# Interleaving of the last attention group's drain with the first half of the MLP

A Trainium2 kernel in Tile, reviewed for correctness before it was run.

## The reference

~~~python
import numpy as np
import jax
import jax.numpy as jnp
def _softmax(x, axis=-1):
    return jax.nn.softmax(x, axis=axis)
def _gelu(x):
    return jax.nn.gelu(x, approximate=True)
def _silu(x):
    return jax.nn.silu(x)
def _sigmoid(x):
    return jax.nn.sigmoid(x)
def _layernorm(x, axis=-1, eps=1e-05):
    m = jnp.mean(x, axis=axis, keepdims=True)
    v = jnp.var(x, axis=axis, keepdims=True)
    return (x - m) / jnp.sqrt(v + eps)
def _scatter_add(tgt, idx, src, axis=0):
    return tgt.at[idx].add(src)
def _segment_sum(src, seg, n):
    return jax.ops.segment_sum(src, seg, n)
kernel_name = 'mk_xattn_seq_d2_seqx_r4_f3f353'
def setup_inputs(seed: int=0):
    np.random.seed(seed)
    _w = jnp.asarray
    def _rec_inputs():
        import jax
        import jax.numpy as jnp
        _rk = jax.random.key(seed)
        x = -0.000125 + 0.9999 * jax.random.normal(jax.random.fold_in(_rk, 1), (8, 100, 512), jnp.float32)
        _lenS = 100 - jax.random.randint(jax.random.fold_in(_rk, 7), (8,), 0, max(1, 100 // 4) + 1, jnp.int32)
        _lenS2 = 361 - jax.random.randint(jax.random.fold_in(_rk, 8), (8,), 0, max(1, 361 // 4) + 1, jnp.int32)
        _ctx_2048P = jax.random.normal(jax.random.fold_in(_rk, 11), (8, 16, 512), jnp.float32)
        _ctx_2048c = jax.random.dirichlet(jax.random.fold_in(_rk, 511), 0.3 * jnp.ones((16,), jnp.float32), (8, 361))
        _ctx_2048t = jnp.einsum('bsk,bkd->bsd', _ctx_2048c, _ctx_2048P)
        _ctx_2048t = _ctx_2048t * jax.lax.rsqrt(jnp.mean(jnp.square(_ctx_2048t)) + 1e-12) * 0.953939
        ctx_2048 = -0.00401388 + 1.00018 * (_ctx_2048t + 0.3 * jax.random.normal(jax.random.fold_in(_rk, 611), (8, 361, 512), jnp.float32))
        return (x, ctx_2048)
    x, ctx_2048 = _rec_inputs()
    def _L0_xattn_setup():
        import jax, jax.numpy as jnp
        import numpy as np
        H = 512
        B, L, S = (4, 1024, 10)
        key = jax.random.key(seed)
        k1, k2, k3, k4, k5, k6 = jax.random.split(key, 6)
        scale = 1.0 / np.sqrt(H)
        return {'h_english': jax.random.normal(k1, (B, L, H), dtype=jnp.float32), 'h_lojban': jax.random.normal(k2, (B, S, H), dtype=jnp.float32), 'w_q': jax.random.normal(k3, (H, H), dtype=jnp.float32) * scale, 'w_k': jax.random.normal(k4, (H, H), dtype=jnp.float32) * scale, 'w_v': jax.random.normal(k5, (H, H), dtype=jnp.float32) * scale, 'w_o': jax.random.normal(k6, (H, H), dtype=jnp.float32) * scale, 'alpha': jnp.float32(0.1)}
    _L0_xattn_all = _L0_xattn_setup()
    _L0_xattn_in = {k: v for k, v in _L0_xattn_all.items() if k in ('w_q', 'w_k', 'w_v', 'w_o', 'alpha')}
    del _L0_xattn_all
    def _L1_xattn_setup():
        import jax, jax.numpy as jnp
        import numpy as np
        B, Q, S1, S2 = (4, 64, 512, 512)
        D, H, K, F = (512, 16, 128, 2048)
        LN_EPS = 1e-05
        def _layer_norm(x, scale, offset):
            mu = jnp.mean(x, axis=-1, keepdims=True)
            var = jnp.var(x, axis=-1, keepdims=True)
            return (x - mu) * jax.lax.rsqrt(var + LN_EPS) * scale + offset
        def _cross_attention(q_in, kv_in, wq, bq, wk, bk, wv, bv, wo, bo, bias_k, bias_v):
            b, q_len, _ = q_in.shape
            t = kv_in.shape[1]
            qh = (q_in @ wq + bq).reshape(b, q_len, H, K)
            kh = (kv_in @ wk + bk).reshape(b, t, H, K)
            vh = (kv_in @ wv + bv).reshape(b, t, H, K)
            kh = jnp.concatenate([kh, jnp.broadcast_to(bias_k, (b, 1, H, K))], axis=1)
            vh = jnp.concatenate([vh, jnp.broadcast_to(bias_v, (b, 1, H, K))], axis=1)
            scale = jnp.sqrt(jnp.asarray(K, q_in.dtype))
            logits = jnp.einsum('bqhk,bthk->bhqt', qh, kh) / scale
            weights = jax.nn.softmax(logits, axis=-1)
            ctx = jnp.einsum('bhqt,bthk->bqhk', weights, vh).reshape(b, q_len, H * K)
            return ctx @ wo + bo
        def _forward(x, xf_1, xf_2, ln1_scale, ln1_offset, wq1, bq1, wk1, bk1, wv1, bv1, wo1, bo1, bias_k1, bias_v1, ln2_scale, ln2_offset, wq2, bq2, wk2, bk2, wv2, bv2, wo2, bo2, bias_k2, bias_v2, ln_mlp_scale, ln_mlp_offset, w_fc1, b_fc1, w_fc2, b_fc2):
            res = x
            h = _layer_norm(x, ln1_scale, ln1_offset)
            x = res + _cross_attention(h, xf_1, wq1, bq1, wk1, bk1, wv1, bv1, wo1, bo1, bias_k1, bias_v1)
            res = x
            h = _layer_norm(x, ln2_scale, ln2_offset)
            x = res + _cross_attention(h, xf_2, wq2, bq2, wk2, bk2, wv2, bv2, wo2, bo2, bias_k2, bias_v2)
            h = _layer_norm(x, ln_mlp_scale, ln_mlp_offset)
            h = jax.nn.gelu(h @ w_fc1 + b_fc1, approximate=False) @ w_fc2 + b_fc2
            return x + h
        key = jax.random.key(seed)
        ks = iter(jax.random.split(key, 64))
        def rn(shape, s=0.02):
            return jax.random.normal(next(ks), shape, jnp.float32) * s
        inp = {'x': rn((B, Q, D), 1.0), 'xf_1': rn((B, S1, D), 1.0), 'xf_2': rn((B, S2, D), 1.0)}
        for i in (1, 2):
            inp[f'ln{i}_scale'] = jnp.ones((D,), jnp.float32)
            inp[f'ln{i}_offset'] = jnp.zeros((D,), jnp.float32)
            inp[f'wq{i}'] = rn((D, H * K))
            inp[f'bq{i}'] = jnp.zeros((H * K,), jnp.float32)
            inp[f'wk{i}'] = rn((D, H * K))
            inp[f'bk{i}'] = jnp.zeros((H * K,), jnp.float32)
            inp[f'wv{i}'] = rn((D, H * K))
            inp[f'bv{i}'] = jnp.zeros((H * K,), jnp.float32)
            inp[f'wo{i}'] = rn((H * K, D))
            inp[f'bo{i}'] = jnp.zeros((D,), jnp.float32)
            inp[f'bias_k{i}'] = rn((1, 1, H, K))
            inp[f'bias_v{i}'] = rn((1, 1, H, K))
        inp['ln_mlp_scale'] = jnp.ones((D,), jnp.float32)
        inp['ln_mlp_offset'] = jnp.zeros((D,), jnp.float32)
        inp['w_fc1'] = rn((D, F))
        inp['b_fc1'] = jnp.zeros((F,), jnp.float32)
        inp['w_fc2'] = rn((F, D))
        inp['b_fc2'] = jnp.zeros((D,), jnp.float32)
        return inp
    _L1_xattn_all = _L1_xattn_setup()
    _L1_xattn_in = {k: v for k, v in _L1_xattn_all.items() if k in ('ln1_scale', 'ln1_offset', 'wq1', 'bq1', 'wk1', 'bk1', 'wv1', 'bv1', 'wo1', 'bo1', 'bias_k1', 'bias_v1', 'ln2_scale', 'ln2_offset', 'wq2', 'bq2', 'wk2', 'bk2', 'wv2', 'bv2', 'wo2', 'bo2', 'bias_k2', 'bias_v2', 'ln_mlp_scale', 'ln_mlp_offset', 'w_fc1', 'b_fc1', 'w_fc2', 'b_fc2')}
    del _L1_xattn_all
    return {'x': x, 'ctx_2048': ctx_2048, 'L0_xattn_w_q': _L0_xattn_in['w_q'], 'L0_xattn_w_k': _L0_xattn_in['w_k'], 'L0_xattn_w_v': _L0_xattn_in['w_v'], 'L0_xattn_w_o': _L0_xattn_in['w_o'], 'L0_xattn_alpha': _L0_xattn_in['alpha'], 'L1_xattn_ln1_scale': _L1_xattn_in['ln1_scale'], 'L1_xattn_ln1_offset': _L1_xattn_in['ln1_offset'], 'L1_xattn_wq1': _L1_xattn_in['wq1'], 'L1_xattn_bq1': _L1_xattn_in['bq1'], 'L1_xattn_wk1': _L1_xattn_in['wk1'], 'L1_xattn_bk1': _L1_xattn_in['bk1'], 'L1_xattn_wv1': _L1_xattn_in['wv1'], 'L1_xattn_bv1': _L1_xattn_in['bv1'], 'L1_xattn_wo1': _L1_xattn_in['wo1'], 'L1_xattn_bo1': _L1_xattn_in['bo1'], 'L1_xattn_bias_k1': _L1_xattn_in['bias_k1'], 'L1_xattn_bias_v1': _L1_xattn_in['bias_v1'], 'L1_xattn_ln2_scale': _L1_xattn_in['ln2_scale'], 'L1_xattn_ln2_offset': _L1_xattn_in['ln2_offset'], 'L1_xattn_wq2': _L1_xattn_in['wq2'], 'L1_xattn_bq2': _L1_xattn_in['bq2'], 'L1_xattn_wk2': _L1_xattn_in['wk2'], 'L1_xattn_bk2': _L1_xattn_in['bk2'], 'L1_xattn_wv2': _L1_xattn_in['wv2'], 'L1_xattn_bv2': _L1_xattn_in['bv2'], 'L1_xattn_wo2': _L1_xattn_in['wo2'], 'L1_xattn_bo2': _L1_xattn_in['bo2'], 'L1_xattn_bias_k2': _L1_xattn_in['bias_k2'], 'L1_xattn_bias_v2': _L1_xattn_in['bias_v2'], 'L1_xattn_ln_mlp_scale': _L1_xattn_in['ln_mlp_scale'], 'L1_xattn_ln_mlp_offset': _L1_xattn_in['ln_mlp_offset'], 'L1_xattn_w_fc1': _L1_xattn_in['w_fc1'], 'L1_xattn_b_fc1': _L1_xattn_in['b_fc1'], 'L1_xattn_w_fc2': _L1_xattn_in['w_fc2'], 'L1_xattn_b_fc2': _L1_xattn_in['b_fc2']}
def reference(x, ctx_2048, L0_xattn_w_q, L0_xattn_w_k, L0_xattn_w_v, L0_xattn_w_o, L0_xattn_alpha, L1_xattn_ln1_scale, L1_xattn_ln1_offset, L1_xattn_wq1, L1_xattn_bq1, L1_xattn_wk1, L1_xattn_bk1, L1_xattn_wv1, L1_xattn_bv1, L1_xattn_wo1, L1_xattn_bo1, L1_xattn_bias_k1, L1_xattn_bias_v1, L1_xattn_ln2_scale, L1_xattn_ln2_offset, L1_xattn_wq2, L1_xattn_bq2, L1_xattn_wk2, L1_xattn_bk2, L1_xattn_wv2, L1_xattn_bv2, L1_xattn_wo2, L1_xattn_bo2, L1_xattn_bias_k2, L1_xattn_bias_v2, L1_xattn_ln_mlp_scale, L1_xattn_ln_mlp_offset, L1_xattn_w_fc1, L1_xattn_b_fc1, L1_xattn_w_fc2, L1_xattn_b_fc2):
    import jax
    import jax.numpy as jnp
    def _L0_xattn_ref(h_english, h_lojban, w_q, w_k, w_v, w_o, alpha):
        import jax, jax.numpy as jnp
        import numpy as np
        H = 512
        B, L, S = (4, 1024, 10)
        h = h_english.shape[-1]
        q = jnp.einsum('blh,oh->blo', h_english, w_q)
        k = jnp.einsum('bsh,oh->bso', h_lojban, w_k)
        v = jnp.einsum('bsh,oh->bso', h_lojban, w_v)
        scores = jnp.einsum('blh,bsh->bls', q, k) / jnp.sqrt(jnp.float32(h))
        probs = jax.nn.softmax(scores, axis=-1)
        context = jnp.einsum('bls,bsh->blh', probs, v)
        delta = jnp.einsum('blh,oh->blo', context, w_o)
        return h_english + alpha * delta
    def _L1_xattn_ref(x, xf_1, xf_2, ln1_scale, ln1_offset, wq1, bq1, wk1, bk1, wv1, bv1, wo1, bo1, bias_k1, bias_v1, ln2_scale, ln2_offset, wq2, bq2, wk2, bk2, wv2, bv2, wo2, bo2, bias_k2, bias_v2, ln_mlp_scale, ln_mlp_offset, w_fc1, b_fc1, w_fc2, b_fc2):
        import jax, jax.numpy as jnp
        import numpy as np
        B, Q, S1, S2 = (4, 64, 512, 512)
        D, H, K, F = (512, 16, 128, 2048)
        LN_EPS = 1e-05
        def _layer_norm(x, scale, offset):
            mu = jnp.mean(x, axis=-1, keepdims=True)
            var = jnp.var(x, axis=-1, keepdims=True)
            return (x - mu) * jax.lax.rsqrt(var + LN_EPS) * scale + offset
        def _cross_attention(q_in, kv_in, wq, bq, wk, bk, wv, bv, wo, bo, bias_k, bias_v):
            b, q_len, _ = q_in.shape
            t = kv_in.shape[1]
            qh = (q_in @ wq + bq).reshape(b, q_len, H, K)
            kh = (kv_in @ wk + bk).reshape(b, t, H, K)
            vh = (kv_in @ wv + bv).reshape(b, t, H, K)
            kh = jnp.concatenate([kh, jnp.broadcast_to(bias_k, (b, 1, H, K))], axis=1)
            vh = jnp.concatenate([vh, jnp.broadcast_to(bias_v, (b, 1, H, K))], axis=1)
            scale = jnp.sqrt(jnp.asarray(K, q_in.dtype))
            logits = jnp.einsum('bqhk,bthk->bhqt', qh, kh) / scale
            weights = jax.nn.softmax(logits, axis=-1)
            ctx = jnp.einsum('bhqt,bthk->bqhk', weights, vh).reshape(b, q_len, H * K)
            return ctx @ wo + bo
        def _forward(x, xf_1, xf_2, ln1_scale, ln1_offset, wq1, bq1, wk1, bk1, wv1, bv1, wo1, bo1, bias_k1, bias_v1, ln2_scale, ln2_offset, wq2, bq2, wk2, bk2, wv2, bv2, wo2, bo2, bias_k2, bias_v2, ln_mlp_scale, ln_mlp_offset, w_fc1, b_fc1, w_fc2, b_fc2):
            res = x
            h = _layer_norm(x, ln1_scale, ln1_offset)
            x = res + _cross_attention(h, xf_1, wq1, bq1, wk1, bk1, wv1, bv1, wo1, bo1, bias_k1, bias_v1)
            res = x
            h = _layer_norm(x, ln2_scale, ln2_offset)
            x = res + _cross_attention(h, xf_2, wq2, bq2, wk2, bk2, wv2, bv2, wo2, bo2, bias_k2, bias_v2)
            h = _layer_norm(x, ln_mlp_scale, ln_mlp_offset)
            h = jax.nn.gelu(h @ w_fc1 + b_fc1, approximate=False) @ w_fc2 + b_fc2
            return x + h
        return _forward(x, xf_1, xf_2, ln1_scale, ln1_offset, wq1, bq1, wk1, bk1, wv1, bv1, wo1, bo1, bias_k1, bias_v1, ln2_scale, ln2_offset, wq2, bq2, wk2, bk2, wv2, bv2, wo2, bo2, bias_k2, bias_v2, ln_mlp_scale, ln_mlp_offset, w_fc1, b_fc1, w_fc2, b_fc2)
    x = _L0_xattn_ref(x, ctx_2048, L0_xattn_w_q, L0_xattn_w_k, L0_xattn_w_v, L0_xattn_w_o, L0_xattn_alpha)
    x = _L1_xattn_ref(x, ctx_2048, ctx_2048, L1_xattn_ln1_scale, L1_xattn_ln1_offset, L1_xattn_wq1, L1_xattn_bq1, L1_xattn_wk1, L1_xattn_bk1, L1_xattn_wv1, L1_xattn_bv1, L1_xattn_wo1, L1_xattn_bo1, L1_xattn_bias_k1, L1_xattn_bias_v1, L1_xattn_ln2_scale, L1_xattn_ln2_offset, L1_xattn_wq2, L1_xattn_bq2, L1_xattn_wk2, L1_xattn_bk2, L1_xattn_wv2, L1_xattn_bv2, L1_xattn_wo2, L1_xattn_bo2, L1_xattn_bias_k2, L1_xattn_bias_v2, L1_xattn_ln_mlp_scale, L1_xattn_ln_mlp_offset, L1_xattn_w_fc1, L1_xattn_b_fc1, L1_xattn_w_fc2, L1_xattn_b_fc2)
    return x
_drawn_inputs = setup_inputs
def setup_inputs(seed=0):
    import zlib
    import numpy as np
    out = dict(_drawn_inputs(seed))
    spreads = {'L1_xattn_ln1_scale': (1.0, 0.6),
     'L1_xattn_ln1_offset': (0.0, 0.8),
     'L1_xattn_bq1': (0.0, 0.8),
     'L1_xattn_bk1': (0.0, 2.0),
     'L1_xattn_bv1': (0.0, 0.1),
     'L1_xattn_bo1': (0.0, 0.1),
     'L1_xattn_ln2_scale': (1.0, 0.6),
     'L1_xattn_ln2_offset': (0.0, 0.8),
     'L1_xattn_bq2': (0.0, 0.8),
     'L1_xattn_bk2': (0.0, 2.0),
     'L1_xattn_bv2': (0.0, 0.1),
     'L1_xattn_bo2': (0.0, 0.1),
     'L1_xattn_ln_mlp_scale': (1.0, 0.2),
     'L1_xattn_ln_mlp_offset': (0.0, 0.349),
     'L1_xattn_b_fc1': (0.0, 0.1),
     'L1_xattn_b_fc2': (0.0, 0.1)}
    factors = {'L0_xattn_w_q': 2.946,
     'L0_xattn_w_k': 3.037,
     'L1_xattn_wq1': 3.904,
     'L1_xattn_wk1': 3.82,
     'L1_xattn_bias_k1': 64.0,
     'L1_xattn_bias_v1': 64.0,
     'L1_xattn_wq2': 3.895,
     'L1_xattn_wk2': 3.818,
     'L1_xattn_bias_k2': 64.0,
     'L1_xattn_bias_v2': 64.0}
    for name, (base, spread) in spreads.items():
        noise = np.random.default_rng([zlib.crc32(name.encode()), seed]).standard_normal(out[name].shape)
        drawn = base * np.exp(spread * noise) if base else spread * noise
        out[name] = jnp.asarray(drawn.astype(out[name].dtype))
    for name, factor in factors.items():
        out[name] = (out[name] * factor).astype(out[name].dtype)
    return out
~~~

## The kernel before

This version deadlocked:

~~~text
DeadlockException: Deadlock detected!
Tile g_0_8_11229 (needed by I-11235, InstActivation from kernel.py::523) is waiting for a slot of tag 'o' of pool 'o' (bufs=2); all of that tag's slots are held by g_0_0_11141, oT_1_3_10548.
Tile wo_1_3_1_1_11272 (needed by I-11273, InstDMACopy from kernel.py::103) is waiting for a slot of tag 'w' of pool 'w' (bufs=6); all of that tag's slots are held by f1_0_5_10770, f1_0_6_11159, f1_0_7_11219, wo_1_3_0_0_11178, wo_1_3_0_1_11195, wo_1_3_1_0_11250.
Tile po_1_3_14_11260 (needed by I-11261, InstMatmult from kernel.py::483) is waiting for a slot of tag 'ps_mm' of pool 'ps_mm' (bufs=3); all of that tag's slots are held by pg_0_10_11252, pg_0_8_11230, pg_0_9_11244.
If the tiles on a line above must be live at the same time, raise bufs= for their tag or give some of them another tag.
  line 644, in kernel: with tile.TileContext(nc) as tc:
~~~

~~~python
import math
from contextlib import ExitStack
import concourse.bass as bass
import concourse.tile as tile
from concourse import mybir
from concourse.masks import make_identity
from concourse._compat import with_exitstack
F32 = mybir.dt.float32
AF = mybir.ActivationFunctionType
ALU = mybir.AluOpType
AX = mybir.AxisListType
PSUM = bass.MemoryType.PSUM
DRAM = bass.MemoryType.DRAM
B, L, S, D = 8, 100, 361, 512
H, K, F = 16, 128, 2048
P = 128
DT = D // P
S1 = S + 1
TS = S - 2 * P
QB = 2
NQ = QB * L
R = H * L
NG = 4
TILES = ((0, 1, 2), (3, 4, 5), (6, 7, 8), (9, 10, 11, 12))
ROWS = ((0, 384), (384, 768), (768, 1152), (1152, 1600))
WHOLE = ((0, 1, 2), (3, 4, 5, 6), (7, 8, 9, 10), (11, 12, 13, 14, 15))
GWIDTH = 448
LN_EPS = 1e-5
W_SLOTS, V_SLOTS, C_SLOTS, P_SLOTS = 6, 2, 3, 5
class Ring:
    def __init__(self, pool, shape, tag, slots, fill):
        self.pool, self.shape, self.tag, self.slots, self.fill = pool, shape, tag, slots, fill
        self.order, self.left, self.tiles, self.next = [], {}, {}, 0
    def plan(self, key):
        if key not in self.left:
            self.order.append(key)
            self.left[key] = 0
        self.left[key] += 1
    def issue(self):
        while self.next < len(self.order):
            if self.next >= self.slots and self.left[self.order[self.next - self.slots]]:
                return
            key = self.order[self.next]
            name = "_".join(map(str, key))
            self.tiles[key] = self.pool.tile(self.shape, F32, tag=self.tag, name=name)
            self.fill(key, self.tiles[key])
            self.next += 1
    def used(self, key):
        self.left[key] -= 1
        if not self.left[key]:
            del self.tiles[key]
@with_exitstack
def two_cross_attentions(ctx: ExitStack, tc: tile.TileContext, a: dict, out: bass.AP):
    nc = tc.nc
    const = ctx.enter_context(tc.tile_pool(name="const", bufs=1))
    wpool = ctx.enter_context(tc.tile_pool(name="w", bufs=W_SLOTS))
    vpool = ctx.enter_context(tc.tile_pool(name="v", bufs=V_SLOTS))
    cpool = ctx.enter_context(tc.tile_pool(name="c", bufs=C_SLOTS))
    opool = ctx.enter_context(tc.tile_pool(name="o", bufs=2))
    work = ctx.enter_context(tc.tile_pool(name="work", bufs=2))
    small = ctx.enter_context(tc.tile_pool(name="small", bufs=6))
    dram = ctx.enter_context(tc.tile_pool(name="scratch", bufs=1, space=DRAM))
    ps_s = ctx.enter_context(tc.tile_pool(name="ps_s", bufs=3, space=PSUM))
    ps_t = ctx.enter_context(tc.tile_pool(name="ps_t", bufs=2, space=PSUM))
    ps_mm = ctx.enter_context(tc.tile_pool(name="ps_mm", bufs=3, space=PSUM))
    def psum(pool, shape, name):
        return pool.tile(shape, F32, tag=pool.name, name=name)
    cTd = [dram.tile([P, DT * S], F32, tag=f"cTd{b}", name=f"cTd{b}") for b in range(B)]
    wkd = {}
    for l in range(2):
        for p in range(H // 2):
            wkd[l, p] = dram.tile([P, 2 * D], F32, tag=f"wkd{l}_{p}", name=f"wkd{l}_{p}")
    sbd, pbd = {}, {}
    for l in range(2):
        for b in range(B):
            sbd[l, b] = dram.tile([1, R], F32, tag=f"sbd{l}_{b}", name=f"sbd{l}_{b}")
            pbd[l, b] = dram.tile([1, R], F32, tag=f"pbd{l}_{b}", name=f"pbd{l}_{b}")
    def rows_of(ap):
        return ap.rearrange("(c p) n -> p c n", p=P)
    def fill_w(key, t):
        kind = key[0]
        if kind in ("wq", "wqe", "wkr", "wv"):
            l, p = key[1], key[-1]
            name = {"wq": "wq", "wqe": "wq", "wkr": "wk", "wv": "wv"}[kind]
            src = rows_of(a[f"L1_xattn_{name}{l + 1}"][:, p * 2 * K : (p + 1) * 2 * K])
        elif kind == "wkT":
            if key[2] == 0:
                return
            nc.sync.dma_start(out=t, in_=wkd[key[1], key[3]])
            return
        elif kind == "wo":
            l, _, c, half = key[1:]
            src = a[f"L1_xattn_wo{l + 1}"][half * 1024 : (half + 1) * 1024, c * P : (c + 1) * P]
            src = src.rearrange("(h p) n -> p h n", p=P)
        elif kind == "f1":
            src = rows_of(a["L1_xattn_w_fc1"][:, key[2] * 256 : (key[2] + 1) * 256])
        elif kind == "f2":
            c, half = key[2:]
            src = a["L1_xattn_w_fc2"][half * 1024 : (half + 1) * 1024, c * P : (c + 1) * P]
            src = src.rearrange("(h p) n -> p h n", p=P)
        else:
            return
        nc.sync.dma_start(out=t.rearrange("p (c n) -> p c n", c=src.shape[1]), in_=src)
    def fill_ctx(key, t):
        src = a["ctx_2048"][key[2]]
        nc.sync.dma_start(out=t[:, :2, :], in_=src[: 2 * P].rearrange("(c p) n -> p c n", p=P))
        nc.sync.dma_start(out=t[:TS, 2, :], in_=src[2 * P :])
    def fill_cT(key, t):
        if key[1] >= 0:
            nc.sync.dma_start(out=t.rearrange("p c s -> p (c s)"), in_=cTd[key[2]])
    rings = {
        "w": Ring(wpool, [P, 1024], "w", W_SLOTS, fill_w),
        "v": Ring(vpool, [P, 1024], "v", V_SLOTS, fill_w),
        "ctx": Ring(cpool, [P, 3, D], "ctx", C_SLOTS, fill_ctx),
        "cT": Ring(cpool, [P, DT, S], "cT", C_SLOTS, fill_cT),
    }
    def w4(key):
        return rings["w"].tiles[key].rearrange("p (c n) -> p c n", c=DT)
    def w8(key):
        return rings["w"].tiles[key].rearrange("p (h n) -> p h n", h=8)
    def w2(key):
        return rings["w"].tiles[key].rearrange("p (h n) -> p h n", h=2)
    units = []
    def unit(fn, *keys):
        return fn, keys
    def emit():
        for _, keys in units:
            for ring, key in keys:
                rings[ring].plan(key)
        for ring in rings.values():
            ring.issue()
        for fn, keys in units:
            fn()
            for ring, key in keys:
                rings[ring].used(key)
                rings[ring].issue()
    Z = const.tile([P, DT, QB, R], F32, tag="Z", name="Z")
    zf = Z.rearrange("p c b r -> p (c b r)")
    def carve(i):
        return zf[:, i * 2048 : (i + 1) * 2048].rearrange("p (c n) -> p c n", c=DT)
    wq0, wk0, wqk, wv0, wo0, woT = (carve(i) for i in range(6))
    wvo = carve(0)
    nc.sync.dma_start(out=wq0, in_=rows_of(a["L0_xattn_w_q"]))
    nc.sync.dma_start(out=wk0, in_=rows_of(a["L0_xattn_w_k"]))
    xs = []
    for b in range(B):
        xb = const.tile([L, D], F32, tag=f"x{b}", name=f"x{b}")
        nc.scalar.dma_start(out=xb, in_=a["x"][b])
        xs.append(xb)
    ident = const.tile([P, P], F32, tag="ident", name="ident")
    make_identity(nc, ident)
    alpha = const.tile([P, 1], F32, tag="alpha", name="alpha")
    nc.gpsimd.dma_start(out=alpha, in_=a["L0_xattn_alpha"].partition_broadcast(P))
    VA = ("bq1", "bk1", "bias_k1", "bv1", "bias_v1", "b_fc1")
    VC = ("bq2", "bk2", "bias_k2", "bv2", "bias_v2")
    VB = ("ln1_scale", "ln1_offset", "ln2_scale", "ln2_offset", "ln_mlp_scale", "ln_mlp_offset")
    VB += ("bo1", "bo2", "b_fc2")
    def rows_tile(names, n, i):
        t = zf[: len(names) * n, 12288 + i * P : 12288 + (i + 1) * P]
        for i, v in enumerate(names):
            v = a["L1_xattn_" + v]
            v = v.rearrange("o t h k -> (o t h) k") if len(v.shape) == 4 else v.rearrange("(h k) -> h k", k=P)
            nc.gpsimd.dma_start(out=t[i * n : (i + 1) * n, :], in_=v)
        return t
    rows_a = rows_tile(VA, H, 0)
    rows_c = rows_tile(VC, H, 1)
    rows_b = rows_tile(VB, DT, 2)
    vecs = const.tile([P, len(VA) + len(VC), H], F32, tag="vecs", name="vecs")
    vec_b = const.tile([P, len(VB), DT], F32, tag="vec_b", name="vec_b")
    vec = {v: vecs[:, i, :] for i, v in enumerate(VA + VC)}
    dv = const.tile([P, 2, H], F32, tag="dv", name="dv")
    dq = const.tile([P, 2, H], F32, tag="dq", name="dq")
    ones = const.tile([P, 1], F32, tag="ones", name="ones")
    nc.gpsimd.memset(ones, 1.0)
    E = const.tile([P, 2, DT, H], F32, tag="E", name="E")
    e0 = const.tile([H, 2], F32, tag="e0", name="e0")
    half = const.tile([L, 1], F32, tag="half", name="half")
    nc.gpsimd.memset(half, -0.5)
    mv = const.tile([L, B, 2], F32, tag="mv", name="mv")
    rstd = const.tile([L, B], F32, tag="rstd", name="rstd")
    ps_ = [const.tile([P, 3 * P], F32, tag=f"p{i}", name=f"p{i}") for i in range(P_SLOTS)]
    for t in ps_:
        nc.gpsimd.memset(t[:, S1:], 0.0)
    def vectors():
        for names, t, n, dst in (
            (VA, rows_a, H, vecs[:, : len(VA), :]),
            (VC, rows_c, H, vecs[:, len(VA) :, :]),
            (VB, rows_b, DT, vec_b),
        ):
            m = len(names) * n
            pv = psum(ps_mm, [P, m], "pv")
            nc.tensor.transpose(pv, t, ident[:m, :m])
            nc.vector.tensor_copy(dst.rearrange("p n h -> p (n h)"), pv)
        for l in range(2):
            n = l + 1
            nc.vector.tensor_tensor(dv[:, l, :], vec[f"bias_v{n}"], vec[f"bv{n}"], ALU.subtract)
            nc.vector.tensor_tensor(dq[:, l, :], vec[f"bias_k{n}"], vec[f"bk{n}"], ALU.subtract)
            nc.vector.tensor_tensor(dq[:, l, :], dq[:, l, :], vec[f"bq{n}"], ALU.mult)
            pe = psum(ps_mm, [H, 1], f"pe{l}")
            nc.tensor.matmul(pe, dq[:, l, :], ones, start=True, stop=True)
            nc.vector.tensor_scalar(e0[:, l : l + 1], pe, 1.0 / math.sqrt(K), None, ALU.mult)
    count = [0]
    evacs = [0]
    def evacuate(dst, src):
        evacs[0] += 1
        if evacs[0] % 2:
            nc.vector.tensor_copy(dst, src)
        else:
            nc.scalar.copy(dst, src)
    def bias_score(i, rows, nsb):
        nc.gpsimd.tensor_copy(ps_[i % P_SLOTS][:rows, S:S1], nsb)
    def exps(i, sc, rows, n, nsb):
        p = ps_[i % P_SLOTS]
        nm = small.tile([P, 1], F32, tag="nm", name=f"nm_{i}")
        den = small.tile([P, 1], F32, tag="den", name=f"den_{i}")
        nc.vector.tensor_scalar(
            p[:rows, :S], sc[:rows, :S], -1.0, nsb, ALU.mult, ALU.min, accum_out=nm[:rows]
        )
        nc.scalar.activation(
            p[:rows, :n], p[:rows, :n], AF.Exp, bias=nm[:rows], scale=-1.0, accum_out=den[:rows]
        )
        return den
    def normalise(i, den, rows, n):
        p = ps_[i % P_SLOTS]
        rden = small.tile([P, 1], F32, tag="rden", name=f"rden_{i}")
        nc.vector.reciprocal(rden[:rows], den[:rows])
        nc.gpsimd.tensor_scalar(p[:rows, :n], p[:rows, :n], rden[:rows], 1.0, ALU.mult, ALU.mult)
    def transposed(i, rows, dst):
        p = ps_[i % P_SLOTS]
        pt = psum(ps_t, [P, 3, P], f"ppt_{i}")
        for k in range(3):
            nc.tensor.transpose(pt[:, k, :rows], p[:rows, k * P : (k + 1) * P], ident[:rows, :rows])
        evacuate(dst, pt[:, :, :rows])
    def ln_stats(b):
        st = small.tile([L, 6], F32, tag="stats", name=f"stats_{b}")
        nc.vector.bn_stats(st, xs[b])
        nc.vector.bn_aggr(mv[:, b, :], st)
        var = small.tile([L, 1], F32, tag="var", name=f"var_{b}")
        nc.vector.tensor_scalar(var, mv[:, b, 1:2], LN_EPS, None, ALU.add)
        nc.gpsimd.tensor_tensor(rstd[:, b : b + 1], var, half, ALU.pow)
    xT = opool.tile([P, DT, B * L], F32, tag="o", name="xT")
    qT0 = opool.tile([P, DT, B * L], F32, tag="o", name="qT0")
    def first():
        nc.sync.dma_start(out=wv0, in_=rows_of(a["L0_xattn_w_v"]))
        nc.sync.dma_start(out=wo0, in_=rows_of(a["L0_xattn_w_o"]))
        for m in range(DT):
            ps = psum(ps_mm, [P, D], f"pqk_{m}")
            for c in range(DT):
                nc.tensor.matmul(
                    ps, wq0[:, c, m * P : (m + 1) * P], wk0[:, c, :], start=(c == 0), stop=(c == DT - 1)
                )
            nc.scalar.mul(wqk[:, m, :], ps, 1.0 / math.sqrt(D))
        for c in range(DT):
            for hf in range(2):
                pt = psum(ps_t, [P, 4 * L], f"px_{c}_{hf}")
                for n in range(4):
                    nc.tensor.transpose(
                        pt[:, n * L : (n + 1) * L], xs[4 * hf + n][:, c * P : (c + 1) * P], ident[:L, :L]
                    )
                nc.vector.tensor_copy(xT[:, c, hf * 4 * L : (hf + 1) * 4 * L], pt)
        vectors()
        for m in range(DT):
            for hf in range(2):
                cols = slice(hf * 4 * L, (hf + 1) * 4 * L)
                ps = psum(ps_mm, [P, 4 * L], f"pq0_{m}_{hf}")
                for c in range(DT):
                    nc.tensor.matmul(
                        ps, wqk[:, c, m * P : (m + 1) * P], xT[:, c, cols], start=(c == 0), stop=(c == DT - 1)
                    )
                nc.vector.tensor_copy(qT0[:, m, cols], ps)
        for c in range(DT):
            ps = psum(ps_mm, [P, D], f"pwoT_{c}")
            for r in range(DT):
                nc.tensor.transpose(ps[:, r * P : (r + 1) * P], wo0[:, r, c * P : (c + 1) * P], ident)
            nc.scalar.copy(woT[:, c, :], ps)
        for m in range(DT):
            ps = psum(ps_mm, [P, D], f"pvo_{m}")
            for c in range(DT):
                nc.tensor.matmul(
                    ps, wv0[:, c, m * P : (m + 1) * P], woT[:, c, :], start=(c == 0), stop=(c == DT - 1)
                )
            nc.scalar.copy(wvo[:, m, :], ps)
    def ctx_transposed(b):
        ct, cx = rings["cT"].tiles["cT", -1, b], rings["ctx"].tiles["ctx", -1, b]
        for c in range(DT):
            ps = psum(ps_mm, [P, S], f"pcT_{b}_{c}")
            for t in range(3):
                w = TS if t == 2 else P
                nc.tensor.transpose(ps[:, t * P : t * P + w], cx[:w, t, c * P : (c + 1) * P], ident[:w, :w])
            evacuate(ct[:, c, :], ps)
        nc.sync.dma_start(out=cTd[b], in_=ct.rearrange("p c s -> p (c s)"))
    den0 = {}
    def l0_scores(b):
        i = count[0]
        count[0] += 1
        ct = rings["cT"].tiles["cT", -1, b]
        sc = psum(ps_s, [P, S], f"sc0_{b}")
        for c in range(DT):
            nc.tensor.matmul(
                sc[:L], qT0[:, c, b * L : (b + 1) * L], ct[:, c, :], start=(c == 0), stop=(c == DT - 1)
            )
        den0[b] = i, exps(i, sc, L, S, None)
    def l0_out(b):
        i, den = den0.pop(b)
        normalise(i, den, L, S)
        cx = rings["ctx"].tiles["ctx", -1, b]
        pT = work.tile([P, 3, GWIDTH], F32, tag="pT", name=f"pT0_{b}", bufs=3)
        transposed(i, L, pT[:, :, :L])
        xc = work.tile([P, DT, L], F32, tag="h", name=f"xc_{b}")
        ps = psum(ps_mm, [P, DT, L], f"pxc_{b}")
        for c in range(DT):
            for t in range(3):
                w = TS if t == 2 else P
                nc.tensor.matmul(
                    ps[:, c, :], cx[:w, t, c * P : (c + 1) * P], pT[:w, t, :L], start=(t == 0), stop=(t == 2)
                )
        nc.scalar.copy(xc, ps)
        ps = psum(ps_mm, [L, D], f"pd0_{b}")
        for c in range(DT):
            nc.tensor.matmul(ps, xc[:, c, :], wvo[:, c, :], start=(c == 0), stop=(c == DT - 1))
        nc.vector.scalar_tensor_tensor(xs[b], ps, alpha[:L], xs[b], ALU.mult, ALU.add)
        ln_stats(b)
    def key0(kind, b):
        return kind, (kind, -1, b)
    units.append(unit(first))
    units.append(unit(lambda: ctx_transposed(0), key0("ctx", 0), key0("cT", 0)))
    for b in range(B):
        units.append(unit(lambda b=b: l0_scores(b), key0("cT", b)))
        if b + 1 < B:
            units.append(unit(lambda b=b: ctx_transposed(b + 1), key0("ctx", b + 1), key0("cT", b + 1)))
        units.append(unit(lambda b=b: l0_out(b), key0("ctx", b)))
    hTs = {}
    def normed(n, q, c):
        if c == 0:
            if (n, q // 2) not in hTs:
                hTs[n, q // 2] = work.tile([P, DT, 2 * NQ], F32, tag="hT", name=f"hT_{n}_{q}", bufs=1)
            for j in range(QB):
                b = q * QB + j
                h = work.tile([L, D], F32, tag="h", name=f"h_{n}_{b}")
                nc.vector.tensor_scalar(
                    h, xs[b], mv[:, b, 0:1], rstd[:, b : b + 1], ALU.subtract, ALU.mult
                )
                hTs["rows", j] = h
        pt = psum(ps_t, [P, NQ], f"ph_{n}_{q}_{c}")
        for j in range(QB):
            nc.tensor.transpose(
                pt[:, j * L : (j + 1) * L], hTs["rows", j][:, c * P : (c + 1) * P], ident[:L, :L]
            )
        dst = hTs[n, q // 2][:, c, (q % 2) * NQ : (q % 2 + 1) * NQ]
        nc.vector.tensor_scalar(
            dst, pt, vec_b[:, 2 * n, c : c + 1], vec_b[:, 2 * n + 1, c : c + 1], ALU.mult, ALU.add
        )
    def bias_keys(l, p):
        w = w4(("wqe", l, p))
        tmp = w4(("tmp", l, p))
        n = l + 1
        cols = slice(p * 2 * K, (p + 1) * 2 * K)
        dk = work.tile([P, 2, 2 * K], F32, tag="h", name=f"dk_{l}_{p}")
        nc.sync.dma_start(
            out=dk[:, 0, :],
            in_=a[f"L1_xattn_bias_k{n}"].rearrange("o t h k -> (o t h k)")[cols].partition_broadcast(P),
        )
        nc.sync.dma_start(out=dk[:, 1, :], in_=a[f"L1_xattn_bk{n}"][cols].partition_broadcast(P))
        nc.gpsimd.tensor_tensor(dk[:, 0, :], dk[:, 0, :], dk[:, 1, :], ALU.subtract)
        for c in range(DT):
            nc.gpsimd.tensor_tensor(tmp[:, c, :], w[:, c, :], dk[:, 0, :], ALU.mult)
        e = small.tile([P, DT, 2], F32, tag="e", name=f"e_{l}_{p}", bufs=2)
        nc.vector.tensor_reduce(e, tmp.rearrange("p c (h k) -> p c h k", h=2), AX.X, ALU.add)
        nc.vector.tensor_scalar(E[:, l, :, 2 * p : 2 * p + 2], e, 1.0 / math.sqrt(K), None, ALU.mult)
    nsbs = {}
    def bias_scores(l, q):
        hT = hTs[l, q // 2][:, :, (q % 2) * NQ : (q % 2 + 1) * NQ]
        ps = psum(ps_mm, [H, NQ], f"psb_{l}_{q}")
        for c in range(DT):
            nc.tensor.matmul(ps, E[:, l, c, :], hT[:, c, :], start=(c == 0), stop=(c == DT - 1))
        sT = work.tile([H, NQ], F32, tag="sT", name=f"sT_{l}_{q}", bufs=1)
        nc.vector.tensor_scalar(sT, ps, e0[:, l : l + 1], -1.0, ALU.add, ALU.mult)
        nsb = work.tile([P, QB, 13], F32, tag="nsb", name=f"nsb_{l}_{q}")
        for j in range(QB):
            d = sbd[l, q * QB + j]
            nc.sync.dma_start(
                out=d.rearrange("o (h t) -> (o h) t", h=H), in_=sT[:, j * L : (j + 1) * L]
            )
            d = d.rearrange("o r -> (o r)")
            with nc.allow_non_contiguous_dma(reason="one number per partition"):
                nc.sync.dma_start(out=nsb[:, j, :12], in_=d[: 12 * P].rearrange("(t p) -> p t", p=P))
                nc.sync.dma_start(out=nsb[:64, j, 12:13], in_=d[12 * P :].rearrange("(t p) -> p t", p=64))
        nsbs[l, q] = nsb
    def wk_transposed(l, p):
        raw, wkT = w4(("wkr", l, p)), w2(("wkT", l, 0, p))
        for j in range(2):
            pt = psum(ps_t, [P, D], f"pwk_{l}_{p}_{j}")
            for c in range(DT):
                nc.tensor.transpose(pt[:, c * P : (c + 1) * P], raw[:, c, j * K : (j + 1) * K], ident)
            evacuate(wkT[:, j, :], pt)
        nc.sync.dma_start(out=wkd[l, p], in_=rings["w"].tiles["wkT", l, 0, p])
    qs = {}
    def queries(l, q, h):
        w = w4(("wq", l, q, h // 2))
        ps = psum(ps_mm, [P, NQ], f"pq_{l}_{q}_{h}")
        for c in range(DT):
            nc.tensor.matmul(
                ps,
                w[:, c, (h % 2) * K : (h % 2 + 1) * K],
                hTs[l, q // 2][:, c, (q % 2) * NQ : (q % 2 + 1) * NQ],
                start=(c == 0),
                stop=(c == DT - 1),
            )
        qs[h] = work.tile([P, NQ], F32, tag="q", name=f"q_{l}_{q}_{h}", bufs=3)
        nc.vector.tensor_scalar(
            qs[h], ps, vec[f"bq{l + 1}"][:, h : h + 1], 1.0 / math.sqrt(K), ALU.add, ALU.mult
        )
    def wide_queries(l, q, h):
        w = w2(("wkT", l, q, h // 2))
        for c2 in range(2):
            ps = psum(ps_mm, [P, 2, NQ], f"pqw_{l}_{q}_{h}_{c2}")
            for c in range(2):
                cc = 2 * c2 + c
                nc.tensor.matmul(
                    ps[:, c, :], w[:, h % 2, cc * P : (cc + 1) * P], qs[h], start=True, stop=True
                )
            evacuate(
                Z[:, 2 * c2 : 2 * c2 + 2, :, h * L : (h + 1) * L],
                ps.rearrange("p c (b t) -> p c b t", b=QB),
            )
    pTs, dens = {}, {}
    def row_tile(l, q, j, t):
        i = count[0]
        count[0] += 1
        rows = min(P, R - t * P)
        nsb = nsbs[l, q][:rows, j, t : t + 1]
        bias_score(i, rows, nsb)
        ct = rings["cT"].tiles["cT", l, q * QB + j]
        sc = psum(ps_s, [P, S], f"sc_{l}_{q}_{j}_{t}")
        for c in range(DT):
            nc.tensor.matmul(
                sc[:rows], Z[:, c, j, t * P : t * P + rows], ct[:, c, :], start=(c == 0), stop=(c == DT - 1)
            )
        dens[l, q, j, t] = i, exps(i, sc, rows, S1, nsb)
    def row_tile_normed(l, q, j, t):
        i, den = dens[l, q, j, t]
        normalise(i, den, min(P, R - t * P), S1)
    def row_tile_transposed(l, q, g, j, t):
        i, _ = dens.pop((l, q, j, t))
        rows = min(P, R - t * P)
        if t == TILES[g][0]:
            pTs[l, q, g, j] = work.tile([P, 3, GWIDTH], F32, tag="pT", name=f"pT_{l}_{q}_{g}_{j}", bufs=3)
        off = t * P - ROWS[g][0]
        transposed(i, rows, pTs[l, q, g, j][:, :, off : off + rows])
        if t == TILES[g][-1]:
            r0, r1 = ROWS[g]
            b = q * QB + j
            nc.sync.dma_start(out=pbd[l, b][:, r0:r1], in_=pTs[l, q, g, j][TS : TS + 1, 2, : r1 - r0])
    def mixed(l, q, g, j, c):
        cx = rings["ctx"].tiles["ctx", l, q * QB + j]
        r0, r1 = ROWS[g]
        ps = psum(ps_mm, [P, r1 - r0], f"pc_{l}_{q}_{g}_{j}_{c}")
        pT = pTs[l, q, g, j]
        for k in range(3):
            w = TS if k == 2 else P
            nc.tensor.matmul(
                ps, cx[:w, k, c * P : (c + 1) * P], pT[:w, k, : r1 - r0], start=(k == 0), stop=(k == 2)
            )
        evacuate(Z[:, c, j, r0:r1], ps)
    oTs, pbs = {}, {}
    def bias_probs(l, q, g):
        h0, h1 = WHOLE[g][0], WHOLE[g][-1] + 1
        t = work.tile([P, QB, 500], F32, tag="pb", name=f"pb_{l}_{q}_{g}", bufs=1)
        for j in range(QB):
            src = pbd[l, q * QB + j].rearrange("o r -> (o r)")[h0 * L : h1 * L]
            nc.sync.dma_start(out=t[:, j, : (h1 - h0) * L], in_=src.partition_broadcast(P))
        pbs[l, q] = t, h0
    def head_out(l, q, h):
        if (l, q) not in oTs:
            oTs[l, q] = opool.tile([P, H, NQ], F32, tag="o", name=f"oT_{l}_{q}")
        w = rings["v"].tiles["wv", l, q, h // 2].rearrange("p (c n) -> p c n", c=DT)
        t, h0 = pbs[l, q]
        add = work.tile([P, QB, L], F32, tag="add", name=f"add_{l}_{q}_{h}")
        off = (h - h0) * L
        nc.gpsimd.tensor_scalar(add, t[:, :, off : off + L], dv[:, l, h : h + 1], 1.0, ALU.mult, ALU.mult)
        ps = psum(ps_mm, [P, NQ], f"po_{l}_{q}_{h}")
        for c in range(DT):
            nc.tensor.matmul(
                ps,
                w[:, c, (h % 2) * K : (h % 2 + 1) * K],
                Z[:, c, :, h * L : (h + 1) * L],
                start=(c == 0),
                stop=(c == DT - 1),
            )
        nc.vector.scalar_tensor_tensor(
            oTs[l, q][:, h, :],
            ps,
            vec[f"bv{l + 1}"][:, h : h + 1],
            add.rearrange("p b t -> p (b t)"),
            ALU.add,
            ALU.add,
        )
    ys = {}
    def attn_out(l, q, c):
        if c == 0:
            ys[l, q] = work.tile([P, DT, NQ], F32, tag="y", name=f"y_{l}_{q}", bufs=1)
        ps = psum(ps_mm, [P, NQ], f"pwo_{l}_{q}_{c}")
        for h in range(H):
            w = w8(("wo", l, q, c, h // 8))
            nc.tensor.matmul(ps, w[:, h % 8, :], oTs[l, q][:, h, :], start=(h == 0), stop=(h == H - 1))
        nc.scalar.activation(ys[l, q][:, c, :], ps, AF.Identity, bias=vec_b[:, 6 + l, c : c + 1])
    def back(y, off, b, then):
        ps = psum(ps_t, [L, D], f"pb_{b}")
        for c in range(DT):
            nc.tensor.transpose(ps[:, c * P : (c + 1) * P], y[:, c, off : off + L], ident)
        nc.vector.tensor_tensor(xs[b], ps, xs[b], ALU.add)
        then(b)
    gs = {}
    def hidden(hf, f):
        if f % 8 == 0:
            gs[hf, f // 8] = opool.tile([P, 8, 2 * NQ], F32, tag="o", name=f"g_{hf}_{f}")
        w = w4(("f1", hf, f // 2))
        ps = psum(ps_mm, [P, 2 * NQ], f"pg_{hf}_{f}")
        for c in range(DT):
            nc.tensor.matmul(
                ps, w[:, c, (f % 2) * P : (f % 2 + 1) * P], hTs[2, hf][:, c, :], start=(c == 0), stop=(c == DT - 1)
            )
        nc.scalar.activation(gs[hf, f // 8][:, f % 8, :], ps, AF.Gelu, bias=vec["b_fc1"][:, f : f + 1])
    def mlp_out(hf, c):
        if c == 0:
            n = DT * 2 * NQ
            ys["mlp", hf] = zf[:, hf * n : (hf + 1) * n].rearrange("p (c t) -> p c t", c=DT)
        ps = psum(ps_mm, [P, 2 * NQ], f"pf_{hf}_{c}")
        for f in range(16):
            w = w8(("f2", hf, c, f // 8))
            nc.tensor.matmul(ps, w[:, f % 8, :], gs[hf, f // 8][:, f % 8, :], start=(f == 0), stop=(f == 15))
        nc.scalar.activation(ys["mlp", hf][:, c, :], ps, AF.Identity, bias=vec_b[:, 8, c : c + 1])
    def store(b):
        nc.sync.dma_start(out=out[b], in_=xs[b])
    W = "w"
    steps = [(l, q, g) for l in range(2) for q in range(B // QB) for g in range(NG)]
    def e_units(l):
        return [
            unit(lambda p=p: bias_keys(l, p), (W, ("wqe", l, p)), (W, ("tmp", l, p))) for p in range(H // 2)
        ]
    def project_units(n):
        l, q, g = steps[n]
        res = []
        if g == 0:
            res += [unit(lambda c=c: normed(l, q, c)) for c in range(DT)]
            res.append(unit(lambda: bias_scores(l, q)))
        later = None
        for h in range(4 * g, 4 * g + 4):
            if q == 0 and h % 2 == 0:
                res.append(
                    unit(
                        lambda p=h // 2: wk_transposed(l, p),
                        (W, ("wkr", l, h // 2)),
                        (W, ("wkT", l, 0, h // 2)),
                    )
                )
            res.append(unit(lambda h=h: queries(l, q, h), (W, ("wq", l, q, h // 2))))
            if later:
                res.append(later)
            later = unit(lambda h=h: wide_queries(l, q, h), (W, ("wkT", l, q, h // 2)))
        res.append(later)
        return res
    def mix_units(n):
        l, q, g = steps[n]
        return [
            unit(lambda j=j, c=c: mixed(l, q, g, j, c), ("ctx", ("ctx", l, q * QB + j)))
            for j in range(QB)
            for c in range(DT)
        ]
    def out_units(n):
        l, q, g = steps[n]
        return [unit(lambda h=h: head_out(l, q, h), ("v", ("wv", l, q, h // 2))) for h in WHOLE[g]]
    def close_units(l, q):
        res = [
            unit(lambda c=c: attn_out(l, q, c), (W, ("wo", l, q, c, 0)), (W, ("wo", l, q, c, 1)))
            for c in range(DT)
        ]
        res += [unit(lambda j=j: back(ys[l, q], j * L, q * QB + j, ln_stats)) for j in range(QB)]
        return res
    def mlp_units(hf):
        res = [unit(lambda q=q, c=c: normed(2, q, c)) for q in (2 * hf, 2 * hf + 1) for c in range(DT)]
        res += [unit(lambda f=f: hidden(hf, f), (W, ("f1", hf, f // 2))) for f in range(F // P)]
        res += [
            unit(lambda c=c: mlp_out(hf, c), (W, ("f2", hf, c, 0)), (W, ("f2", hf, c, 1))) for c in range(DT)
        ]
        res += [unit(lambda j=j: back(ys["mlp", hf], j * L, hf * 4 + j, store)) for j in range(4)]
        return res
    def woven(x, y):
        res, k = [], 0
        for n, u in enumerate(x):
            res.append(u)
            upto = (n + 1) * len(y) // len(x)
            res += y[k:upto]
            k = upto
        return res
    units += e_units(0)
    units += project_units(0)
    for n, (l, q, g) in enumerate(steps):
        fill = []
        if g == 1 and n > 1:
            pl, pq, _ = steps[n - 2]
            fill += close_units(pl, pq)
        ahead = project_units(n + 1) if n + 1 < len(steps) else []
        if n:
            mix = mix_units(n - 1)
            fill += woven(ahead, mix) if ahead else mix
            fill.append(unit(lambda n=n: bias_probs(*steps[n - 1])))
            fill += out_units(n - 1)
        else:
            fill += ahead
        if l == 0 and q == 1:
            fill += e_units(1)[2 * g : 2 * g + 2]
        tiles = [(j, t) for j in range(QB) for t in TILES[g]]
        k = 0
        for i, (j, t) in enumerate(tiles):
            units.append(unit(lambda l=l, q=q, j=j, t=t: row_tile(l, q, j, t), ("cT", ("cT", l, q * QB + j))))
            upto = (i + 1) * len(fill) // len(tiles)
            mid = (k + upto + 1) // 2
            units += fill[k:mid]
            units.append(unit(lambda l=l, q=q, j=j, t=t: row_tile_normed(l, q, j, t)))
            units += fill[mid:upto]
            k = upto
            units.append(unit(lambda l=l, q=q, g=g, j=j, t=t: row_tile_transposed(l, q, g, j, t)))
    n = len(steps) - 1
    drain = mix_units(n) + [unit(lambda: bias_probs(*steps[n]))] + out_units(n) + close_units(1, B // QB - 1)
    units += woven(drain, mlp_units(0))
    units += mlp_units(1)
    emit()
_OUT = ((B, L, D), "float32")
def kernel(**inputs):
    import numpy as _np
    import concourse.bacc as _bacc
    from concourse.bass_utils import run_bass_kernel_spmd as _run
    nc = _bacc.Bacc("TRN2", target_bir_lowering=False, num_devices=1)
    arrays, args = {}, {}
    for name, value in inputs.items():
        v = _np.ascontiguousarray(value)
        arrays[f"in_{name}_dram"] = v
        args[name] = nc.dram_tensor(
            f"in_{name}_dram", v.shape, mybir.dt.from_np(v.dtype), kind="ExternalInput"
        ).ap()
    shape, dtype = _OUT
    out = nc.dram_tensor("out_0_dram", shape, mybir.dt.from_np(_np.dtype(dtype)), kind="ExternalOutput").ap()
    with tile.TileContext(nc) as tc:
        two_cross_attentions(tc, args, out)
    r = _run(nc, [arrays], core_ids=[0])
    return r.results[0]["out_0_dram"]
~~~

## The change

The kernel is a work list of units. The tail weaves the last attention group's mixing, head outputs and output projection with MLP work, so that TensorE stays busy. This version weaves in only the first 16 MLP units: eight normalise-and-transpose units and hidden blocks 0 to 7. The second bank of hidden activations, the MLP output and the whole second half then follow the drain.

~~~diff
--- before.py
+++ after.py
@@ -622,10 +622,11 @@
             k = upto
             units.append(unit(lambda l=l, q=q, g=g, j=j, t=t: row_tile_transposed(l, q, g, j, t)))
     n = len(steps) - 1
     drain = mix_units(n) + [unit(lambda: bias_probs(*steps[n]))] + out_units(n) + close_units(1, B // QB - 1)
-    units += woven(drain, mlp_units(0))
-    units += mlp_units(1)
+    mlp = mlp_units(0)
+    units += woven(drain, mlp[:16])
+    units += mlp[16:] + mlp_units(1)
     emit()
 _OUT = ((B, L, D), "float32")
 def kernel(**inputs):
     import numpy as _np
~~~

## The check

The check is the build for the chip, then a run in the instruction-level simulator with its race detector on. The run must end, and the outputs must be finite and agree with the reference within bounds. The ways it can end:

A. it passes
B. a data race: two accesses to the same memory (SBUF, PSUM or DRAM) that nothing orders, a PSUM bank conflict among them
C. a semaphore race: a wait that different increments can meet, or an increment or clear that is not ordered with a wait and can change what the wait sees
D. deadlock or hang: instructions wait on each other for ever, whether the build finds the cycle, the simulator stops, or the run times out
E. NaN or inf turns up in an output or on the way
F. wrong values: finite, but they differ from the reference by more than the check allows
G. a read of memory that was never written or still holds another tile's data, or an access out of bounds
H. the build refuses the kernel: no space, an operand or instruction that the hardware rules do not allow, or a check of the builder such as low-precision accumulation
I. the chip stops the program with an error

## The review, before the run

**Tag `o` (bufs=2), where the earlier build stuck.** `drain` has 8 + 1 + 5 + 6 = 20 units and `mlp[:16]` is 8 `normed` plus hidden f=0..7. With `upto = (n + 1) * 16 // 20`, f=0 follows drain unit 12 (head 13), and f=7 follows unit 20.
- `oT_1_2` is last read by `close_units(1, 2)` in step (1,3,1). `g_0_0` therefore shares the two slots with `oT_1_3` only.
- `g_0_8` is first written by mlp[16], after all four `attn_out(1, 3, c)`, so `oT_1_3` has no reader left.
- `g_1_0` and `g_1_8` come after every `mlp_out(0, c)`.

Code order is now feasible with two slots. Because each tag is allocated in code order, reordering other work cannot recreate the cycle.

**Ring `w` (6 slots).** The tail order is f1_0_0, f1_0_1, wo00, wo01, wo10, wo11, wo20, wo21, f1_0_2, wo30, wo31, f1_0_3, f1_0_4 and so on. Each key needs the key six places earlier to be finished.
- wo20 needs f1_0_0, which is done after f=1.
- wo21 needs f1_0_1, which is done after f=3, and f=3 runs between `attn_out` 0 and 1.
- f1_0_6 needs f1_0_2, which is done after f=5.
- The f2 keys are used once each.

No unit reaches a key that was not issued, and no more than six tiles are live.

**Other single-buffered tags.**
- `hT`: the l=1 tile's last reader is `queries(1, 3, 15)`, emitted before the drain. `hT_2_2` starts after hidden f=15 of half 0.
- `y`: `ys[1, 2]` is finished in step (1,3,1).
- `pb`: the previous tile's last `head_out` precedes the drain's `bias_probs`.
- `h`: two row tiles per `normed` group, and no drain unit uses this tag.

**PSUM.** 3 + 2 + 3 tiles fill eight banks, and the widest tile is 512 fp32, one bank. Each tail unit holds at most one bank and evacuates it. The `pg_0_8..10` tiles that blocked `po_1_3_14` are now emitted after it. Accumulation groups sharing a bank (`pxc`, `pqw`) run one after another, so a later start flag clears bits of finished sums only.

**Z reuse.** `ys["mlp", hf]` overlays `zf[:, hf * n : (hf + 1) * n]`. All `mixed` writes and `head_out` reads of Z precede `mlp_out` in code, and the views belong to one tile, so the write-after-read edge is tracked. The two halves occupy columns 0–1599 and 1600–3199.

**Data readiness.** `normed(2, 0..1)` needs batches 0–3, whose `back` and `ln_stats` ended steps earlier. Batches 6 and 7 end in the drain, before `mlp_units(1)`. The DRAM scratch writes (`cTd`, `wkd`, `sbd`, `pbd`) precede their reads in code order, prefetch included.

**Closures.** The drain lambda reads `n`, which is not rebound in that scope before `emit()`.

**Space.** The SBUF sum is near 206 KiB per partition against about 208 KiB usable. That is tight but unchanged, and the earlier build had already reached slot scheduling.

**Numerics.** Bias scores use `bias_k - bk`, consistent with dropping the shift shared by all keys. The output adds `bv` plus p·(bias_v − bv). The row maximum is removed before the exponential. The arithmetic stays fp32.

**Least trusted place.** `nc.gpsimd.memset(t[:, S1:], 0.0)` starts at column 362. In the first attention layer `exps` writes columns 0–360 only, and `bias_score` has not run yet. Column 361 is therefore unwritten when `transposed` reads `p[:rows, 256:384]`. A NaN there lands on partition 105 of block 2 of `pT`. The consumer reads `pT[:w, t, :L]` with w = TS = 105, so partitions 0–104, and the NaN never enters a sum. It would matter only if the check stops at a non-finite intermediate. The code is unchanged here, but the earlier build never ran far enough to prove it.

Chances: A 0.76, B 0.03, C 0.01, D 0.06, E 0.05, F 0.04, G 0.03, H 0.02, I 0.00.

Forecast: A.

## The result

The version produced NaN or inf.

~~~text
NonfiniteError: ppt_0_485 has 100 nan elements, 0.26041666666666663%
~~~

## The repair

A later version passed the same check. Against the failing version:

~~~diff
--- before.py
+++ after.py
@@ -180,7 +180,7 @@
     rstd = const.tile([L, B], F32, tag="rstd", name="rstd")
     ps_ = [const.tile([P, 3 * P], F32, tag=f"p{i}", name=f"p{i}") for i in range(P_SLOTS)]
     for t in ps_:
-        nc.gpsimd.memset(t[:, S1:], 0.0)
+        nc.gpsimd.memset(t[:, S:], 0.0)
     def vectors():
         for names, t, n, dst in (
             (VA, rows_a, H, vecs[:, : len(VA), :]),
~~~

## Why

**The fault.** One probability column of the first attention layer is never written, and a transpose reads it.

The five `p` buffers come from `const.tile([P, 3 * P], F32, ...)`, so each has 384 columns. Three writers matter before the first transpose:

- `nc.gpsimd.memset(t[:, S1:], 0.0)` starts at S1 = 362 and zeroes columns 362–383.
- `l0_scores` calls `exps(i, sc, L, S, None)`. The `tensor_scalar` in it writes `p[:rows, :S]`, columns 0–360. The activation writes `p[:rows, :n]` with n = S, the same columns.
- `normalise(i, den, L, S)` again covers columns 0–360.

Column 361 belongs to the bias key. Its writers are `bias_score`, which writes `S:S1`, and the `exps` and `normalise` calls with n = S1. All of these are called only from the second layer's `row_tile` and `row_tile_normed`, which come later. At this point column 361 still holds the simulator's NaN fill.

**How the message comes about.** `count` starts at 0 and `l0_scores(0)` is the first to take a number. Hence i = 0, the buffer is `ps_[0]` and the PSUM tile is `ppt_0`, handled in `l0_out(0)`.

There `transposed(i, L, ...)` runs with rows = 100 and always moves three full blocks, `p[:rows, k * P : (k + 1) * P]`. Block k = 2 is columns 256–383. Column 361 is element 361 − 256 = 105 of it, so it becomes partition 105 of `pt[:, 2, :100]`. That is 100 NaN elements.

`evacuate(dst, pt[:, :, :rows])` reads 128 × 3 × 100 = 38,400 elements, and 100 / 38,400 = 0.2604 %. This matches the message in count and in percentage. One transpose output alone has 12,800 elements, which would give 0.78 %.

**Not from this change.** The diff moved only the weave of the tail. The memset and the first layer are the same in the version before, which stopped at the build with a deadlock and never executed. The re-weave only let the run reach this old line.

**The repair.** `nc.gpsimd.memset(t[:, S:], 0.0)` starts at column 361. Every column that `exps` leaves out in the first layer is now zero on all partitions, in all five buffers. The three blocks are then fully written before any transpose.

The zero does no harm later. The second layer's `bias_score` overwrites column 361 for its rows before `exps` reads `p[:rows, :n]` with n = S1.

This removes the read of unwritten memory; it does not hide it. By the code, however, no output depended on that value. The first layer's matmuls read `pT[:w, t, :L]` with w = TS = 105 for the last block, partitions 0–104. After the evacuation, partition 105 of that block is read only as `[TS : TS + 1, 2, ...]` in the second layer, from tiles written there. The failing version's outputs were never compared (not run).

The repair is a single line and leaves the new weave in place. The pass therefore also shows that the weave builds and gives values within the check's bounds.

**Not settled.** The figures fit the operand of `evacuate`, but they also fit everything the three transposes wrote in the tile. Which instruction raised the error cannot be told from the figures alone. The other four buffers have the same gap by reading, but the run stopped at the first.

## On a chip

By the code, no output on a chip would depend on column 361, whose contents the code does not set before the transpose. They would land on partition 105 of the last block, which the first layer's matmuls, reading partitions 0–104, never use. This rests on the kernel's code; no chip run is shown.

## The review in hindsight

The review found the exact place, column and partition, named it as least trusted, and then chose another letter, giving E 0.05. The sentence "It would matter only if the check stops at a non-finite intermediate." is true; the step that went wrong is the weight given to it. The review left that condition open and priced it as unlikely, although letter E itself covers a NaN on the way to an output.

It also let the consumer decide: "the NaN never enters a sum". That is right for the matmuls that read `pT`, but two instructions touch the value before that. The transpose reads it on TensorE, and `evacuate(dst, pt[:, :, :rows])` copies all 128 partitions, partition 105 included. The review had followed column 361 through those two lines into `pT`; on that path a NaN stands in a PSUM tile that is then read, in `l0_out(0)`, on every run in this simulator.

The remark that "the earlier build never ran far enough to prove it" was right. It spoke for a higher chance of E, since the version before had not executed this line.

The conclusion of the slot, ring and PSUM accounting of the new weave held: the one-line repair passed with that weave unchanged.

## What to carry to other kernels

When a buffer is padded once and then read at full padded width by several users, compare the start of the padding with the narrowest user's last written column, not the widest one's. Here 361 columns were written, padding began at 362, and the reader took 384. A NaN in a lane that no later matmul reads still stopped the simulator run. After a build-time deadlock is cured, treat every line as never executed, unchanged ones included.
